# Layers of gated, normalised mixing over a 256 by 256 pair tensor

A Trainium2 kernel in raw Bass, and a series of changes to it. Each change is traced through the code, then its result is given.

The kernel keeps the activations of a 256 by 256 by 64 tensor in SBUF as `xT`, 64 tiles of T = 512 columns. For each layer a projection block writes hidden channels to DRAM, `mix` multiplies the hidden images and collects their sums, and `finish` (or `finish_out` for the last layer) normalises the products, projects them and adds them to `xT`. `Roots` makes the normalising factors: VectorE splits them into three bf16 parts in `three`, and copies on VectorE and ScalarE spread these over four planes of `spread`, which the tensor engine reads. Every phase is one block with a separate instruction stream for each engine. Order between instructions, within one engine too, comes from counted semaphores, and ring buffers are recycled by waits on the consumer's count.

## The inputs

The reference program's inputs, by name, type and shape:

~~~text
x: float32 [1, 256, 256, 64]
L0_conv_Wa1: float32 [64, 16]
L0_conv_ba1: float32 [16]
L0_conv_Wa2: float32 [64, 16]
L0_conv_ba2: float32 [16]
L0_conv_Wb1: float32 [64, 16]
L0_conv_bb1: float32 [16]
L0_conv_Wb2: float32 [64, 16]
L0_conv_bb2: float32 [16]
L0_conv_ln2_g: float32 [16]
L0_conv_ln2_b: float32 [16]
L0_conv_Wg: float32 [64, 64]
L0_conv_bg: float32 [64]
L0_conv_Wz: float32 [16, 64]
L0_conv_bz: float32 [64]
L1_conv_mask: float32 [1, 256, 256]
L1_conv_pi_w: float32 [64, 64]
L1_conv_gi_w: float32 [64, 64]
L1_conv_pi_b: float32 [64]
L1_conv_gi_b: float32 [64]
L1_conv_po_w: float32 [64, 32]
L1_conv_go_w: float32 [64, 32]
L1_conv_po_b: float32 [64]
L1_conv_go_b: float32 [64]
L1_conv_ni_w: float32 [64]
L1_conv_ni_b: float32 [64]
L1_conv_no_w: float32 [32]
L1_conv_no_b: float32 [32]
L2_conv_norm_in_w: float32 [64]
L2_conv_norm_in_b: float32 [64]
L2_conv_g_in_w: float32 [128, 64]
L2_conv_p_in_w: float32 [128, 64]
L2_conv_g_out_w: float32 [64, 64]
L2_conv_norm_out_w: float32 [64]
L2_conv_norm_out_b: float32 [64]
L2_conv_p_out_w: float32 [64, 64]
L3_conv_src_mask: float32 [1, 256]
L3_conv_norm_scale: float32 [64]
L3_conv_norm_bias: float32 [64]
L3_conv_W_left: float32 [64, 64]
L3_conv_b_left: float32 [64]
L3_conv_W_right: float32 [64, 64]
L3_conv_b_right: float32 [64]
L3_conv_W_lgate: float32 [64, 64]
L3_conv_b_lgate: float32 [64]
L3_conv_W_rgate: float32 [64, 64]
L3_conv_b_rgate: float32 [64]
L3_conv_W_ogate: float32 [64, 64]
L3_conv_b_ogate: float32 [64]
L3_conv_out_norm_scale: float32 [64]
L3_conv_out_norm_bias: float32 [64]
L3_conv_W_out: float32 [64, 64]
L3_conv_b_out: float32 [64]
~~~

## The kernel

This version passes the check below. Parts that the changes do not touch are left out, as marked.

~~~python
from contextlib import ExitStack
import numpy as np
import concourse.bass as bass
from concourse import mybir
F32 = mybir.dt.float32
BF16 = mybir.dt.bfloat16
ALU = mybir.AluOpType
ACT = mybir.ActivationFunctionType
ds = bass.ds
P = 128
N = 256
C = 64
HALF = N * N // 2
T = 512
NT = HALF // T
JP = 16
PITCH = HALF + 1024
VP = NT // 2
SB = 5
WIN = 6 * (SB - 1) + 32
K_ID, K_C64, K_C32, K_C16, K_GRP, K_SUM = 0, 128, 256, 384, 512, 640
K_EPS5 = K_SUM + 2 * WIN
K_EPS6, K_POW, K_LATER, K_SEL = K_EPS5 + 1, K_EPS5 + 2, K_EPS5 + 3, K_EPS5 + 5
SEL_IN, SEL_ROW, SEL_4 = 0, 4 * SB, 4 * SB + 32
NSEL = SEL_4 + 4 * P
K_ALL = K_SEL + NSEL
# ... lines 27 to 53 left out
def known(eng, value):
    return value if isinstance(value, int) else eng.snap(value)
def at_least(eng, sem, value):
    if not isinstance(value, int) or value > 0:
        eng.wait_ge(sem, value)
class Steps:
    def __init__(self, sem):
        self.sem, self.n = sem, 0
# ... lines 62 to 66 left out
RAW = (["w12", "wg"] + [f"wz{q}" for q in range(4)]
# ... lines 68 to 70 left out
WEIGHTS = RAW + ["zc"]
SLOT = {name: n for n, name in enumerate(WEIGHTS)}
SLOT["center"] = SLOT["w12"]
VECTORS = ["b12", "bg", "bz", "ln2_g", "ln2_b",
# ... lines 75 to 78 left out
VEC = {name: n for n, name in enumerate(VECTORS)}
FOLDS = [([f"wz{q}" for q in range(4)], ["bz"] * 4, "ln2_g", "ln2_b", K_C16),
# ... lines 81 to 85 left out
FOLDED = [(name, b, f[3]) for f in FOLDS for name, b in zip(f[0], f[1])]
BIAS = {name: n for n, (name, _, _) in enumerate(FOLDED)}
PROJECTIONS = {1: ["gi", "pi"], 2: ["g2", "p2"], 3: ["g3", "p3"]}
OUTPUT_GATE = {2: "go2", 3: "go3"}
STACKED = ["g2", "p2", "g3", "p3"]
class Core:
    def __init__(self, nc, ctx, ins, out):
        self.nc, self.ins, self.out = nc, ins, out
        self.spent = []
        def sb(name, shape, dt=F32):
            return ctx.enter_context(nc.sbuf_tensor(name, shape, dt))
# ... lines 97 to 103 left out
        self.sel = sb("sel", [P, NSEL], BF16)
        self.vec = sb("vec", [P, len(VECTORS)])
        self.bias = sb("bias", [P, len(FOLDED)])
        self.stats = sb("stats", [P, NT, 6])
        self.fold = sb("fold", [P, 16])
        flat = self.stats[:, :, :].rearrange("p n s -> p (n s)")
        self.tile_sums = flat[:, 0:2 * NT].rearrange("p (a n) -> p a n", a=2)
        self.total, self.subset = flat[:, 2 * NT:2 * NT + 2], flat[:, 2 * NT + 2:2 * NT + 4]
        self.first_tile, self.tile_stats = flat[:, 2 * NT + 6:2 * NT + 12], flat[:, 2 * NT + 12:]
        self.shift = self.fold[:, 12:13]
        self.counted_on_vector = {0: list(range(3, NT, 3)), 1: list(range(3, NT, 4)), 2: []}
        self.work = sb("work", [P, 15872])
        self.bank = [ctx.enter_context(nc.psum_tensor(f"bank{n}", [P, T], F32)) for n in range(8)]
        self.hid_d = {0: nc.dram_tensor("hidden0", (2, VP, 2, 32, T), F32).ap(),
                      1: nc.dram_tensor("hidden1", (2, VP, 2, C, T), F32).ap(),
                      2: nc.dram_tensor("hidden_rows", (2, VP, 2, P, T), F32).ap()}
        self.hid_d[3] = self.hid_d[2]
        self.products = {nq: nc.dram_tensor(f"products{nq}", (2, VP, 2, C // nq, T), F32).ap() for nq in (1, 2, 4)}
        self.gate_d = nc.dram_tensor("gate_rows", (P, PITCH), F32).ap()
    def products_of(self, nq, n):
        return self.products[nq][:, nq * n:nq * n + nq].rearrange("w v h c x -> (v h c) w x")
    def spread_factors(self, pe, nq, out, parts, k):
        if nq == 4:
            sel = self.sel[:, SEL_4 + k * P:SEL_4 + k * P + P]
            return pe.matmul(out[:, :], sel, parts, start=True, stop=True)
        n = C // nq
        for q in range(nq):
            for h in range(2):
                row = 4 * (nq * (k // 2) + q) + 2 * h + k % 2
                one = self.sel[:, SEL_ROW + row:SEL_ROW + row + 1].broadcast_to([P, n])
                first = 64 * q + n * h
                mm = pe.matmul(out[first:first + n, :], one, parts, start=True, stop=True)
        return mm
    def area(self, shape, at, dt=F32):
# ... lines 138 to 148 left out
    def sems(self, phase, names):
        if not self.spent or self.spent[-1][0] != phase:
# ... lines 151 to 153 left out
            if len(self.spent) >= 3:
                for s in self.spent[-3][1]:
                    self.nc.release_semaphore(s)
            self.spent.append((phase, []))
        found = [self.nc.alloc_semaphore(f"{phase}_{n}") for n in names.split()]
# ... lines 159 to 183 left out
def vector_layout(ins):
# ... lines 185 to 191 left out
    for name, l in layer.items():
        sides = {"b_gates": ("b_lgate", "b_rgate"), "b_values": ("b_left", "b_right")}.get(name, (name,))
        raw = np.concatenate([ins[f"{l}_conv_{side}"] for side in sides])
        v[:, VEC[name]] = np.tile(raw, P // raw.shape[0])
    return v
def begin(core):
    nc, ins, bank = core.nc, core.ins, core.bank
    KC, BUFS, BANKS, PAIRED = 16, 3, 6, 6
    LOADS, PER = N // KC, KC // 4
    AT_ZC, AT_BIAS, AT_SCALE, AT_CUTS, AT_CUTS_KEPT = 16, 20, 24, 32, 34
# ... lines 202 to 208 left out
    col = lambda name: core.vec[:, VEC[name]:VEC[name] + 1]
    def columns(names, first=0, last=None):
        at = SLOT[names[0]]
        return core.w[:, at + first:at + (last or len(names)), :].rearrange("p n m -> p (n m)")
    cuts = [(n, a, min(a + 4, len(f[0]))) for n, f in enumerate(FOLDS) for a in range(0, len(f[0]), 4)]
    cut_bank = lambda n: bank[BANKS + n % 2][:, 0:(cuts[n][2] - cuts[n][1]) * P]
    with ExitStack() as ctx:
# ... lines 216 to 221 left out
        def _(sp):
            sp.dma_start(consts[:, K_ID:K_ID + P], ins["constants"][:, K_ID:K_ID + P]).then_inc(ident_in, 16)
            for i in range(LOADS):
                at_least(sp, paired, PER * (i - BUFS + 1))
                for h in range(2):
                    sp.dma_start(xin[:, i % BUFS, h * KC * C:(h + 1) * KC * C], x[h, i]).then_inc(landed[i % BUFS], 16)
# ... lines 228 to 263 left out
        def _(dve):
            def scale():
                dve.wait_ge(bias_mm, 1)
                for names, _, scale, _, _ in FOLDS:
                    dve.tensor_scalar(columns(names), columns(names), col(scale), None, ALU.mult).then_inc(scaled, 1)
                for n, (name, b, _) in enumerate(FOLDED):
                    if b:
                        made = dve.tensor_tensor(core.bias[:, n:n + 1], bank[BANKS][:, n:n + 1], col(b), ALU.add)
                    else:
                        made = dve.tensor_copy(core.bias[:, n:n + 1], bank[BANKS][:, n:n + 1])
                    made.then_inc(bias_sb, 1)
                dve.wait_ge(zc_mm, 1)
                dve.tensor_copy(w("zc"), bank[BANKS + 1][:, 0:P]).then_inc(placed, 1)
            for t in range(NT):
                if t == AT_ZC:
                    dve.wait_ge(weights_in, 48)
                    dve.tensor_scalar(zc_t, consts[:, K_C64:K_C64 + P], col("out_norm_scale"), None,
                                      ALU.mult).then_inc(zc_made, 1)
                if t == AT_SCALE:
                    scale()
                dve.wait_ge(turned, t + 1)
                dve.bn_stats(core.stats[:, t, :], bank[t % BANKS][:, :]).then_inc(counted, 1)
        @block.scalar
        def _(act):
            act.dma_start(core.w[:, 0:len(RAW), :], ins["weights"]).then_inc(weights_in, 16)
            act.dma_start(core.vec[:, :], ins["vectors"]).then_inc(weights_in, 16)
            act.dma_start(consts[:, K_ID + P:K_ALL], ins["constants"][:, K_ID + P:K_ALL]).then_inc(weights_in, 16)
            def keep_cut(n):
                f, first, last = cuts[n]
                act.wait_ge(centred, n + 1)
                nc.scalar.copy(columns(FOLDS[f][0], first, last), cut_bank(n)).then_inc(cut_kept, 1)
            for t in range(NT):
                if t >= AT_CUTS_KEPT and t % 2 == 0 and (t - AT_CUTS_KEPT) // 2 < len(cuts):
                    keep_cut((t - AT_CUTS_KEPT) // 2)
                act.wait_ge(counted, t + 1)
                nc.scalar.copy(xT[:, :, 4 * t:4 * t + 4],
                               bank[t % BANKS][:, :].rearrange("q (k p) -> q p k", p=P)).then_inc(kept, 1)
        @block.gpsimd
        def _(pool):
            def constants():
                pool.wait_ge(ident_in, 16)
                pool.wait_ge(weights_in, 48)
                for dst, at, n in ((core.ident, K_ID, P), (core.c64, K_C64, P), (core.grp, K_GRP, P),
                                   (core.summer, K_SUM, 2 * WIN), (core.cols, K_EPS5, 5),
                                   (core.sel, K_SEL, NSEL)):
                    pool.tensor_copy(dst[:, :], consts[:, at:at + n]).then_inc(placed_p, 1)
            for t in range(NT):
                i = t // PER
                if t % PER == 0:
                    pool.wait_ge(landed[i % BUFS], 32 * (i // BUFS) + 32)
                at_least(pool, turned, t - PAIRED + 1)
                tile = xin[:, i % BUFS, :].rearrange("p (h k c) -> p k h c", h=2, k=KC)[:, t % PER * 4:t % PER * 4 + 4]
                pool.tensor_copy(xpix[:, t % PAIRED, :].rearrange("p (k h c) -> p k h c", k=4, h=2),
                                 tile).then_inc(paired, 1)
            constants()
def fold_group_norm(core, layer):
# ... lines 320 to 326 left out
    with ExitStack() as ctx:
# ... lines 328 to 378 left out
        @block.gpsimd
        def _(pool):
            pool.wait_ge(dve_s, 5 + extra)
            pool.tensor_tensor(r, gvar, core.cols[:, 2:3], ALU.pow).then_inc(pow_s, 1)
        @block.tensor
        def _(pe):
            pe.wait_ge(dve_s, 1 if layer == 0 else 2)
            pe.matmul(bank[0][:, 0:1], core.grp[:, :], mean_var[:, 0:1], start=True, stop=True).then_inc(pe_s, 1)
            pe.wait_ge(dve_s, 4 + extra)
            pe.matmul(bank[1][:, 0:1], core.grp[:, :], spread, start=True, stop=True).then_inc(pe_s, 1)
            pe.wait_ge(dve_s, 6 + extra)
            if layer == 0:
                pe.matmul(bank[2][:, 0:1], w("w12"), b, start=True, stop=True).then_inc(pe_s, 1)
                pe.matmul(bank[3][:, 0:1], w("wg"), b, start=True, stop=True).then_inc(pe_s, 1)
            else:
                pe.matmul(bank[2][:, 0:1], core.c64[:, :], b, start=True, stop=True).then_inc(pe_s, 1)
    return b12, bg, ub, gmean
def project0(core, b12):
    nc, bank, xT = core.nc, core.bank, core.xT
    PAIRS, RING, OUT = NT // 2, 4, 3
# ... lines 399 to 405 left out
    with ExitStack() as ctx:
# ... lines 407 to 410 left out
        def _(pe):
            for p in range(PAIRS):
                at_least(pe, two, p - RING + 1)
                for s in range(2):
                    for k, side in enumerate(sides):
                        t = tile(p, k)
                        made = pe.matmul(bank[2 * (p % RING) + s][side, :], wst[:, sides[s]], xT[:, t * T:t * T + T],
                                         start=True, stop=True)
                    made.then_inc(mm, 1)
        @block.scalar
        def _(act):
            def factor(p):
                if p == 0:
                    act.wait_ge(biased, 4)
                act.wait_ge(mm, 2 * p + 1)
                at_least(act, two, p - RING + 1)
                nc.scalar.activation(first[:, p % RING, :], bank[2 * (p % RING)][:, :], ACT.Identity,
                                     bias=b_of[0]).then_inc(one, 1)
            def sigmoid(p):
                act.wait_ge(two, p + 1)
                if p % 2 == 0:
                    at_least(act, stored[p // 2 % OUT], 16 * (p // 2 // OUT))
                nc.scalar.activation(hid[:, p // 2 % OUT, p % 2, :], prod[:, p % RING, :], ACT.Sigmoid).then_inc(act_s, 1)
            for p in range(PAIRS + 1):
                if p < PAIRS:
                    factor(p)
                if p:
                    sigmoid(p - 1)
        @block.vector
        def _(dve):
            for s in range(2):
                for side in sides:
                    dve.tensor_copy(b_of[s][side, :], b12[sides[s], :]).then_inc(biased, 1)
            dve.wait_ge(biased, 4)
            for p in range(PAIRS):
                dve.wait_ge(mm, 2 * p + 2)
                dve.wait_ge(one, p + 1)
                at_least(dve, act_s, p - RING + 1)
                dve.scalar_tensor_tensor(out=prod[:, p % RING, :], in0=bank[2 * (p % RING) + 1][:, :], scalar=b_of[1],
                                         in1=first[:, p % RING, :], op0=ALU.add, op1=ALU.mult).then_inc(two, 1)
        @block.sync
        def _(sp):
            for n in range(PAIRS // 2):
                sp.wait_ge(act_s, 2 * n + 2)
                dst = core.hid_d[0][:, 2 * n:2 * n + 2].rearrange("w v h m x -> (v h m) w x")
                sp.dma_start(dst, hid[:, n % OUT, :, :]).then_inc(stored[n % OUT], 16)
            for b, s in enumerate(stored):
                sp.wait_ge(s, 16 * len(range(b, PAIRS // 2, OUT)))
def project(core, layer, gate_w, value_w, ogate_w, ub, gmean):
    nc, bank, xT = core.nc, core.bank, core.xT
    stacked = ogate_w is not None
    NV = 2 if stacked else 1
    NG = 3 if stacked else 1
    PAIRS = NT // 2
    H, RP = 4, 3
    U, STAT = [bank[0], bank[1], bank[4], bank[5]], [bank[2], bank[3], bank[6], bank[7]]
    SETS_OF_ROOTS = len(STAT)
    FAC = [bank[3], bank[2]]
    GB = [bank[4], bank[5], bank[0], bank[1]] if stacked else [bank[4], bank[5]]
    VB = bank[6:8] if stacked else [bank[6], bank[7], bank[0], bank[1]]
# ... lines 471 to 492 left out
    with ExitStack() as ctx:
# ... lines 494 to 498 left out
        def _(pe):
            def two_tiles(outs, weights, movings, made):
                for out, x, first, second in ((outs[0], movings[0], lower, upper), (outs[1], movings[1], upper, lower)):
                    pe.matmul(out[first, :], weights[lower, lower], x[lower, :], start=True, stop=True)
                    pe.matmul(out[second, :], weights[upper, upper], x[upper, :], start=True,
                              stop=True).then_inc(made, 1)
            def one_half(out, name, t, half, made):
                rows = halves[half]
                for side in halves:
# ... lines 508 to 514 left out
            def mean_squares(s):
                pe.wait_ge(sq_sb, 4 * s + 4)
                for q in range(4):
                    window = WIN * (q % 2) + 6 * (SB - 1 - s % SB)
# ... lines 519 to 521 left out
            def factors(t):
# ... lines 523 to 525 left out
                if t % (4 * SB) == 0:
                    pe.wait_ge(split, 4 * x + 4)
                if t == 0:
                    pe.wait_ge(sd_sb, 2)
                at_least(pe, h_sb, t)
                for n in range(2):
# ... lines 532 to 535 left out
                    mm.then_inc(fac_mm, 1)
            def gate(t, half, n):
                if t < NT:
                    pe.wait_ge(h_sb, t + 1)
                    at_least(pe, gate_sb, n - 3)
                    one_half(GB[n % 4], gate_w, t, half, gate_mm)
            def value(t, half):
                at_least(pe, val_sb, 2 * (t - 1) + half + 1)
                one_half(VB[half], value_w, t, half, val_mm)
# ... lines 545 to 570 left out
            factors(2)
            pe.wait_ge(sq_sb, NT)
            if stacked:
                gate(0, 1, 0)
# ... lines 575 to 583 left out
        def _(act):
            def squares(s):
                at_least(act, sum_mm, s - 1)
                for q in range(4):
                    act.wait_ge(u_mm, 4 * s + q + 1)
                    nc.scalar.activation(sq[:, 4 * (s % 2) + q, :], U[q][:, :], ACT.Square, bias=ub).then_inc(sq_sb, 1)
            def root(x):
                act.wait_ge(sum_mm, last_step(x) + 1)
                at_least(act, split, 4 * x)
                nc.scalar.activation(sd, STAT[x][:, :], ACT.Sqrt, bias=eps).then_inc(sd_sb, 1)
            def sigmoid(n, name, t, column):
                act.wait_ge(gate_mm, n + 1)
                nc.scalar.activation(result(t, column), GB[n % len(GB)][:, :], ACT.Sigmoid,
                                     bias=bias(name)).then_inc(gate_sb, 1)
            def room(u):
                at_least(act, stored[u % RP], 16 * stores * (u // RP))
# ... lines 600 to 623 left out
        @block.gpsimd
        def _(pool):
            for x in range(SETS_OF_ROOTS):
                pool.wait_ge(rec_sb, x + 1)
                pool.tensor_scalar(high[:, 0, :], rec, later[0], None, ALU.mult).then_inc(split, 1)
                pool.wait_ge(split, 4 * x + 1)
                pool.tensor_tensor(rest, rec, high[:, 0, :], ALU.subtract).then_inc(split, 1)
                pool.wait_ge(split, 4 * x + 2)
                pool.tensor_scalar(high[:, 1, :], rest, later[1], None, ALU.mult).then_inc(split, 1)
                pool.wait_ge(split, 4 * x + 3)
                pool.tensor_tensor(parts[:, x, :], rest, high[:, 1, :], ALU.subtract).then_inc(split, 1)
        @block.vector
        def _(dve):
# ... lines 637 to 640 left out
            def normed(t):
# ... lines 642 to 650 left out
                dve.scalar_tensor_tensor(out=h[:, t % H, :], in0=xT[:, t * T:t * T + T], scalar=gmean,
                                         in1=FAC[t % 2][:, :], op0=ALU.subtract, op1=ALU.mult).then_inc(h_sb, 1)
            def gated(t, half=0):
                dve.wait_ge(val_mm, NV * t + half + 1)
                if stacked:
                    dve.wait_ge(gate_sb, 6 * (t // 2) + 2 * (t % 2) + 2 - half)
                else:
                    dve.wait_ge(gate_sb, t + 1)
# ... lines 659 to 679 left out
        def _(sp):
            def swapped(even, lower_odd, upper_odd, u):
                s, odd = u % RP, result(2 * u + 1, 0)
                sp.dma_start(even, result(2 * u, 0)).then_inc(stored[s], 16)
                for to, rows in ((lower_odd, upper), (upper_odd, lower)):
                    sp.dma_start(to, odd[rows, :]).then_inc(stored[s], 16)
            def store(u):
                at, s = 2 * u * T, u % RP
                if not stacked:
                    sp.wait_ge(val_sb, 2 * u + 2)
                    even, odd = (core.hid_d[1][n, u] for n in range(2))
                    swapped(even.rearrange("h c x -> (h c) x"), odd[0], odd[1], u)
                    return
                sp.wait_ge(gate_sb, 6 * u + 6)
                if swap_gate:
                    gates = core.gate_d[:, at:at + 2 * T]
                    swapped(gates[:, 0:T], gates[lower, T:2 * T], gates[upper, T:2 * T], u)
                else:
                    sp.dma_start(core.gate_d[:, at:at + 2 * T], res[:, s, 0, :]).then_inc(stored[s], 16)
                sp.wait_ge(val_sb, 4 * u + 4)
                for half in range(2):
                    sp.dma_start(core.hid_d[layer][:, u, half].rearrange("w c x -> c w x"),
                                 res[:, s, half + 1, :].rearrange("c (w x) -> c w x", w=2)).then_inc(stored[s], 16)
            for u in range(PAIRS):
                store(u)
            for s in range(RP):
                sp.wait_ge(stored[s], 16 * stores * len(range(s, PAIRS, RP)))
def make_mask(core, layer, mask, mask_t):
    nc = core.nc
    with ExitStack() as ctx:
        landed, rep, made = core.sems(f"mask{layer}", "landed rep made")
        block = ctx.enter_context(nc.Block())
        if layer == 1:
            @block.sync
            def _(sp):
                sp.dma_start(mask, core.ins["L1_conv_mask"].rearrange("a (p e) k -> p (a e) k", e=2)).then_inc(landed, 16)
            @block.tensor
            def _(pe):
                pe.wait_ge(landed, 16)
                for kk in range(2):
                    for r in range(2):
                        mm = pe.transpose(core.bank[0][:, kk * N + r * P:kk * N + r * P + P],
                                          mask[:, r, kk * P:kk * P + P], core.ident[:, :])
                mm.then_inc(rep, 1)
            @block.vector
            def _(dve):
                dve.wait_ge(rep, 1)
                dve.tensor_copy(mask_t, core.bank[0][:, :]).then_inc(made, 1)
                dve.wait_ge(made, 1)
# ... lines 729 to 734 left out
        def _(sp):
            sp.dma_start(mcol, m.rearrange("a (p e) -> p (a e)", e=2)).then_inc(landed, 16)
            sp.dma_start(m1[0:1, :], m).then_inc(landed, 16)
        @block.tensor
        def _(pe):
            pe.wait_ge(landed, 32)
            pe.wait_ge(made, 1)
            pe.matmul(core.bank[1][:, 0:N], ones[0:1, :], m1[0:1, :], start=True, stop=True).then_inc(rep, 1)
        @block.vector
        def _(dve):
            dve.memset(ones[0:1, :], 1.0).then_inc(made, 1)
            dve.wait_ge(landed, 32)
            dve.tensor_tensor(msq, mcol, mcol, ALU.mult).then_inc(made, 1)
            dve.wait_ge(rep, 1)
            for k in range(2):
                dve.tensor_scalar(mask[:, k, :], core.bank[1][:, 0:N], mcol[:, k:k + 1], None,
                                  ALU.mult).then_inc(made, 1)
def mix(core, layer, part, channels, offsets, turns, z_row, cz, mask, mask_t, sums):
    nc, bank = core.nc, core.bank
    s1, s2 = sums
    shift, msq = core.fold[:, 11:12], core.fold[:, 8:10]
    LOAD = 4
    X = 2 * N
    nturn = sum(turns)
    masked_turn, masked_load, row_mask = layer == 1 and nturn == 2, layer == 1 and nturn == 0, layer == 3
    zs, at = core.area([4, X], 4 * X)
    ab, at = core.area([4 * LOAD, X], at)
    sq, at = core.area([2, X], at)
    if nturn:
        tt, at = core.area([4, X], at)
    image = core.hid_d[layer]
    zdst = core.products[C // cz]
    def source(first, n):
        return image[:, :, :, first:first + n, :].rearrange("w v h m x -> (v h) w (m x)")
    def to_source(ap):
        return ap.rearrange("p m x -> p (m x)")
    TB = [[bank[0], bank[1]], [bank[2], bank[3]]]
    ZB = [bank[4], bank[5]]
    with ExitStack() as ctx:
        (masked_a, masked_b, turn_mm, ta_sb, tb_sb, z_mm, z_sb, sq_sb, s1_sb, s2_sb, begun, shifted) = core.sems(
            f"mix{layer}{part}", "masked_a masked_b turn_mm ta_sb tb_sb z_mm z_sb sq_sb s1_sb s2_sb begun shifted")
        single = core.sems(f"mix{layer}{part}", " ".join(f"single{c}" for c in range(LOAD)))
        landed = core.sems(f"mix{layer}{part}", "in0 in1")
        stored = core.sems(f"mix{layer}{part}", "st0 st1")
        t_sb = (ta_sb, tb_sb)
        block = ctx.enter_context(nc.Block())
        def slots(o, g):
            first = (g % 2 * 2 + o) * LOAD
            return ab[:, first:first + LOAD, :]
        def loaded(o, c):
            return slots(o, c // LOAD)[:, c % LOAD, :]
# ... lines 786 to 796 left out
        def _(sp):
            for c in range(LOAD):
                for o in range(2):
                    sp.dma_start(to_source(slots(o, 0)[:, c:c + 1, :]), source(offsets[o] + c, 1)).then_inc(single[c], 16)
            for g in range(1, channels // LOAD):
                if nturn == 2:
                    at_least(sp, turn_mm, 2 * LOAD * (g - 1))
                else:
                    at_least(sp, z_mm, LOAD * (g - 1))
                for o in range(2):
                    first = offsets[o] + g * LOAD
                    sp.dma_start(to_source(slots(o, g)), source(first, LOAD)).then_inc(landed[g % 2], 16)
            if layer == 1 and part == 0:
                for s in stored:
                    sp.wait_ge(s, 16 * (channels // 4))
# ... lines 812 to 854 left out
        def _(act):
            def turned(c):
                if turns[0] and not masked_turn:
                    act.wait_ge(turn_mm, nturn * c + 1)
                    at_least(act, z_mm, c - 1)
                    nc.scalar.copy(turned_to(0, c), TB[0][c % 2][:, :]).then_inc(ta_sb, 1)
            def out(c):
                act.wait_ge(z_mm, c + 1)
                if c % 2 == 0:
                    at_least(act, stored[c // 2 % 2], 16 * (c // 4))
                at_least(act, s1_sb, c - 3)
                nc.scalar.copy(zs[:, c % 4, :], ZB[c % 2][:, :]).then_inc(z_sb, 1)
            def square(c):
                if part == 0 and c == 0:
                    act.wait_ge(shifted, 2)
                at_least(act, s2_sb, c - 1)
                nc.scalar.activation(sq[:, c % 2, :], ZB[c % 2][:, :], ACT.Square, bias=shift).then_inc(sq_sb, 1)
            def store(c):
                at = c - 1 + z_row
                act.wait_ge(z_sb, c + 1)
                act.dma_start(zdst[:, :, :, at:at + 2, :].rearrange("w v h c x -> (v h) w (c x)"),
                              zs[:, (c - 1) % 4:(c - 1) % 4 + 2, :].rearrange("p c x -> p (c x)")
                              ).then_inc(stored[c // 2 % 2], 16)
            def finished(c):
                out(c)
                square(c)
                if c % 2:
                    store(c)
            for c in range(channels):
                turned(c)
                if c:
                    finished(c - 1)
            finished(channels - 1)
        @block.vector
        def _(dve):
# ... lines 890 to 915 left out
            def summed(c):
                dve.wait_ge(z_sb, c + 1)
                if part == 0 and c == 0:
                    dve.tensor_reduce(shift, zs[:, 0, :], axis=mybir.AxisListType.X, op=ALU.add).then_inc(shifted, 1)
                    dve.wait_ge(shifted, 1)
                    dve.tensor_scalar(shift, shift, -1.0 / X, None, ALU.mult).then_inc(shifted, 1)
                at_least(dve, s1_sb, c)
                dve.tensor_tensor(s1, s1, zs[:, c % 4, :], ALU.add).then_inc(s1_sb, 1)
                dve.wait_ge(sq_sb, c + 1)
                at_least(dve, s2_sb, c)
                dve.tensor_tensor(s2, s2, sq[:, c % 2, :], ALU.add).then_inc(s2_sb, 1)
# ... lines 927 to 940 left out
class Roots:
    def __init__(self, core, layer, cz, mask, sums, spread, at):
        X = 2 * N
        self.core, self.layer, self.cz, self.spread = core, layer, cz, spread
        self.s1, self.s2 = sums
        self.mask = mask.rearrange("p h k -> p (h k)")
        self.root, at = core.area([X], at)
        self.var, at = core.area([X], at)
        self.rec, at = core.area([X], at)
        self.three, at = core.area([3, X], at, BF16)
        self.squared, self.ready, self.rooted, self.split, self.first, self.others, self.steps = core.sems(
            f"last{layer}", "squared ready rooted split first others steps")
    def on_scalar(self, act):
        core = self.core
        eps = core.cols[:, 1:2] if self.layer == 3 else core.cols[:, 0:1]
        core.nc.scalar.activation(self.root, self.s1, ACT.Square, scale=1.0 / self.cz,
                                  bias=core.fold[:, 11:12]).then_inc(self.squared, 1)
        core.nc.scalar.activation(core.fold[:, 14:15], core.cols[:, 0:1], ACT.Sqrt)
        act.wait_ge(self.ready, 1)
        core.nc.scalar.activation(self.root, self.var, ACT.Sqrt, bias=eps).then_inc(self.rooted, 1)
        for n in range(3):
            act.wait_ge(self.split, n + 1)
            for q in range(1, 4):
                core.nc.scalar.copy(self.spread[32 * n:32 * n + 32, q, :],
                                    self.three[32 * q:32 * q + 32, n, :]).then_inc(self.others, 1)
    def on_vector(self, dve):
        step = Steps(self.steps)
        var, rec, three = self.var, self.rec, self.three
        def then(ins):
            step.done(ins)
            step.wait(dve)
        dve.memset(self.spread[96:128, :, :], 0.0).then_inc(self.first, 1)
        dve.wait_ge(self.squared, 1)
        then(dve.scalar_tensor_tensor(out=var, in0=self.s2, scalar=1.0 / self.cz, in1=self.root, op0=ALU.mult,
                                      op1=ALU.subtract))
        if self.layer == 3:
            then(dve.tensor_tensor(var, var, self.mask, ALU.mult))
            then(dve.tensor_tensor(var, var, self.mask, ALU.mult))
        dve.tensor_scalar(var, var, 0.0, None, ALU.max).then_inc(self.ready, 1)
        dve.wait_ge(self.rooted, 1)
        then(dve.reciprocal(rec, self.root))
        if self.layer == 3:
            then(dve.tensor_tensor(rec, rec, self.mask, ALU.mult))
        dve.tensor_copy(three[:, 0, :], rec).then_inc(self.split, 1)
        dve.wait_ge(self.split, 1)
        then(dve.tensor_tensor(var, rec, three[:, 0, :], ALU.subtract))
        dve.tensor_copy(three[:, 1, :], var).then_inc(self.split, 1)
        dve.wait_ge(self.split, 2)
        dve.tensor_tensor(three[:, 2, :], var, three[:, 1, :], ALU.subtract).then_inc(self.split, 1)
        for n in range(3):
            if n == 2:
                dve.wait_ge(self.split, 3)
            dve.tensor_copy(self.spread[32 * n:32 * n + 32, 0, :], three[0:32, n, :]).then_inc(self.first, 1)
    def wait_spread(self, pe, q):
        if q == 0:
            pe.wait_ge(self.first, 4)
        else:
            pe.wait_ge(self.others, 6 + q)
def finish(core, layer, nq, bg, mask, sums, products_out):
    nc, bank, xT = core.nc, core.bank, core.xT
    cz = C // nq
    UNITS, IN, RING, LAG = NT // nq, 3, 4, 4
    per_quadrant = UNITS // 4
    out_w = {0: [f"wz{q}" for q in range(4)], 1: ["po0", "po1"], 2: ["pout"]}[layer]
    stored_gate = layer == 2
    counts_on_vector = core.counted_on_vector[layer]
    FAC, GB, OB = bank[0:2], bank[2:4], bank[4:8]
    term, at = core.area([RING, T], 0)
    z, at = core.area([IN, 2, T], 4 * T)
    gate, at = core.area([IN, 2, T] if stored_gate else [RING, T], at)
    spread, at = core.area([4, T], at, BF16)
    squares, at = core.area([2, T], at)
    w = lambda name: core.w[:, SLOT[name], :]
    bias = lambda name: core.bias[:, BIAS[name]:BIAS[name] + 1]
    out_b = bias(out_w[0])
    gate_b = bg if layer == 0 else bias("go0") if layer == 1 else None
    tile = lambda t: 2 * nq * (t // nq // 2) + t // nq % 2 + 2 * (t % nq)
    columns = lambda t: xT[:, tile(t) * T:tile(t) * T + T]
    own_rows = lambda q: slice(q * 2 * cz, (q + 1) * 2 * cz)
    with ExitStack() as ctx:
# ... lines 1021 to 1027 left out
        def _(sp):
            for s, n in products_out:
                sp.wait_ge(s, n)
            for i in range(UNITS // 2):
                b = i % IN
                at_least(sp, out_mm, 2 * nq * (i - IN + 1))
                sp.dma_start(z[:, b, :, :], core.products_of(nq, i)).then_inc(landed[b], 16)
                if stored_gate:
                    at_least(sp, term_sb, 2 * (i - IN + 1))
                    sp.dma_start(gate[:, b, :, :].rearrange("p j t -> p (j t)"),
                                 core.gate_d[:, 2 * i * T:2 * i * T + 2 * T]).then_inc(gates_in[b], 16)
        @block.tensor
        def _(pe):
            def factor(s):
                if s >= UNITS:
                    return
                x, k = s // per_quadrant, s % per_quadrant
                if k == 0:
                    roots.wait_spread(pe, x)
                at_least(pe, zn_sb, s - 1)
                core.spread_factors(pe, nq, FAC[s % 2], spread[:, x, :], k).then_inc(fac_mm, 1)
            def gate_product(t, weights, moving):
                at_least(pe, gate_sb, t - 1)
                pe.matmul(GB[t % 2][:, :], weights, moving, start=True, stop=True).then_inc(gate_mm, 1)
            def out_product(t, moving):
                at_least(pe, term_sb, t - 3)
                r = own_rows(t % nq)
                pe.matmul(OB[t % 4][:, :], w(out_w[t % nq])[r, :], moving[r, :], start=True, stop=True).then_inc(out_mm, 1)
            def unit(s):
                tiles = range(nq * s, nq * s + nq)
                moving = z[:, s // 2 % IN, s % 2, :]
                if layer == 0:
                    for t in tiles[0:2]:
                        gate_product(t, w("wg"), columns(t))
                pe.wait_ge(zn_sb, s + 1)
                if layer == 1:
                    for t in tiles:
                        r = own_rows(t % nq)
                        gate_product(t, w(f"go{t % nq}")[r, :], moving[r, :])
                for t in tiles:
                    out_product(t, moving)
                if layer == 0:
                    for t in tiles[2:4]:
                        gate_product(t, w("wg"), columns(t))
            factor(0)
            for s in range(UNITS):
                factor(s + 1)
                unit(s)
        @block.scalar
        def _(act):
            def gated(t):
                act.wait_ge(gate_mm, t + 1)
                at_least(act, term_sb, t - RING + 1)
                nc.scalar.activation(gate[:, t % RING, :], GB[t % 2][:, :], ACT.Sigmoid, bias=gate_b).then_inc(gate_sb, 1)
            def square_sum(t):
                if t in counts_on_vector:
                    return
                act.wait_ge(x_sb, t + 1)
                if t == 0:
                    act.wait_ge(shifted, 3)
                    act.wait_ge(counted, 1)
                n = t - sum(c < t for c in counts_on_vector)
                at_least(act, sq_sb, n - 1)
                nc.scalar.activation(squares[:, n % 2, :], columns(t), ACT.Square, bias=core.shift,
                                     accum_out=core.tile_sums[:, 1, t:t + 1]).then_inc(sq_sb, 1)
            roots.on_scalar(act)
            for t in range(NT + LAG):
                if t < NT and not stored_gate:
                    gated(t)
                if t >= LAG:
                    square_sum(t - LAG)
        @block.gpsimd
        def _(pool):
            for t in range(NT):
                pool.wait_ge(term_sb, t + 1)
                pool.tensor_tensor(columns(t), columns(t), term[:, t % RING, :], ALU.add).then_inc(x_sb, 1)
        @block.vector
        def _(dve):
            def first_shift():
                dve.wait_ge(x_sb, 1)
                dve.bn_stats(core.first_tile, columns(0)).then_inc(shifted, 1)
                dve.wait_ge(shifted, 1)
                dve.bn_aggr(core.total, core.first_tile).then_inc(shifted, 1)
                dve.wait_ge(shifted, 2)
                dve.tensor_scalar(core.shift, core.total[:, 0:1], -1.0, None, ALU.mult).then_inc(shifted, 1)
            def statistics(t):
                if t in counts_on_vector:
                    n = counts_on_vector.index(t)
                    dve.wait_ge(x_sb, t + 1)
                    dve.bn_stats(core.tile_stats[:, 6 * n:6 * n + 6], columns(t)).then_inc(counted, 1)
            def normed(s):
                if s >= UNITS:
# ... lines 1120 to 1150 left out
def finish_out(core, mask, sums, products_out):
    nc, bank, xT = core.nc, core.bank, core.xT
    KC = 8
    PAIRS = NT // 2
    TERMS, RES, IN = 6, 4, 3
    FAC, GB, OB, TR = bank[0:2], bank[2:4], bank[4:6], bank[6:8]
# ... lines 1157 to 1165 left out
    with ExitStack() as ctx:
# ... lines 1167 to 1174 left out
        def _(sp):
            def load(u):
                b = u % IN
                at_least(sp, cen_mm, 2 * (u - IN) + 2)
                sp.dma_start(z[:, b, :, :], core.products_of(1, u)).then_inc(landed[b], 16)
                at_least(sp, term_sb, 2 * (u - IN) + 2)
                sp.dma_start(gate[:, b, :, :].rearrange("p j t -> p (j t)"),
                             core.gate_d[:, u * 2 * T:u * 2 * T + 2 * T]).then_inc(gates_in[b], 16)
            for s, n in products_out:
                sp.wait_ge(s, n)
            for u in range(PAIRS):
                load(u)
        @block.tensor
        def _(pe):
# ... lines 1189 to 1193 left out
            def factors(u):
                q, j = 2 * u // JP, 2 * u % JP
                if j == 0:
                    roots.wait_spread(pe, q)
                at_least(pe, zn_sb, 2 * u)
                for n in range(2):
                    core.spread_factors(pe, 1, FAC[n], spread[:, q, :], j + n).then_inc(fac_mm, 1)
            def centre(u):
                pe.wait_ge(zn_sb, 2 * u + 2)
# ... lines 1203 to 1228 left out
        def _(act):
            def biased(u):
                for t in (2 * u, 2 * u + 1):
                    act.wait_ge(out_mm, t + 1)
                    nc.scalar.activation(term[:, t % TERMS, :], OB[t % 2][:, :], ACT.Identity,
                                         bias=vec("b_out")).then_inc(y_sb, 1)
            def keep(u):
                r = u % RES
                at_least(act, stored[r], 32 * (u // RES))
                to = res[:, r, :].rearrange("p (h k c) -> p h k c", h=2, k=KC)
                for half in range(2):
                    act.wait_ge(turn_mm, 2 * u + half + 1)
                    nc.scalar.copy(to[:, :, 4 * half:4 * half + 4, :],
                                   TR[half][:, :].rearrange("p (k h c) -> p h k c", k=4, h=2)).then_inc(kept, 1)
                act.wait_ge(kept, 2 * u + 2)
                for h in range(2):
                    act.dma_start(dst[h, u], res[:, r, h * KC * C:(h + 1) * KC * C]
                                  ).then_inc(stored[r], 16)
            roots.on_scalar(act)
            for u in range(1, PAIRS + 3):
                if u <= PAIRS:
                    biased(u - 1)
                if u >= 3:
                    keep(u - 3)
            for r in range(RES):
                act.wait_ge(stored[r], 32 * (PAIRS // RES))
        @block.gpsimd
        def _(pool):
            for t in range(NT):
                x = xT[:, t * T:t * T + T]
                pool.wait_ge(y_sb, t + 1)
                pool.tensor_tensor(x, x, term[:, t % TERMS, :], ALU.add).then_inc(x_sb, 1)
        @block.vector
        def _(dve):
            def normed(u):
                dve.wait_ge(landed[u % IN], 16 * (u // IN) + 16)
                for n in range(2):
                    zt = z[:, u % IN, n, :]
                    dve.wait_ge(fac_mm, 2 * u + n + 1)
                    dve.tensor_tensor(zt, FAC[n][:, :], zt, ALU.mult).then_inc(zn_sb, 1)
            def gated(u):
                dve.wait_ge(gates_in[u % IN], 16 * (u // IN) + 16)
                for n in range(2):
                    t = 2 * u + n
                    dve.wait_ge(cen_mm, t + 1)
                    at_least(dve, x_sb, t - TERMS + 1)
                    dve.scalar_tensor_tensor(out=term[:, t % TERMS, :], in0=GB[n][:, :], scalar=vec("out_norm_bias"),
                                             in1=gate[:, u % IN, n, :], op0=ALU.add, op1=ALU.mult).then_inc(term_sb, 1)
            roots.on_vector(dve)
            normed(0)
            for u in range(PAIRS):
                if u + 1 < PAIRS:
                    normed(u + 1)
                gated(u)
# ... lines 1283 to 1308 left out
def kernel(**inputs):
# ... lines 1310 to 1315 left out
    for name, a in {**used, "weights": weight_layout(inputs), "vectors": vector_layout(inputs),
# ... lines 1317 to 1319 left out
        ins[name] = nc.dram_tensor(f"in_{name}", a.shape, mybir.dt.from_np(a.dtype), kind="ExternalInput").ap()
    out = nc.dram_tensor("out", (1, N, N, C), F32, kind="ExternalOutput").ap()
# ... lines 1322 to 1325 left out
~~~

## The check

Each version is built for the chip and then run in the instruction-level simulator with its race detector on. The run must end, and the outputs must be finite and agree with the reference within bounds. A version can fail by a data race (a PSUM bank conflict among them), a semaphore race, a deadlock, NaN or inf, wrong values, a read of memory that it has not written, or a refusal by the build. The simulator fills memory that was never written with NaN and refuses most reads of bytes that still belong to an earlier tile.

## Change 1, to the kernel above

~~~diff
--- before.py
+++ after.py
@@ -995,7 +995,7 @@
         if q == 0:
             pe.wait_ge(self.first, 4)
         else:
-            pe.wait_ge(self.others, 6 + q)
+            pe.wait_ge(self.others, 3 * q)
 def finish(core, layer, nq, bg, mask, sums, products_out):
     nc, bank, xT = core.nc, core.bank, core.xT
     cz = C // nq
~~~

The change turns the count of `others` that `wait_spread` awaits for quadrants 1 to 3 from `6 + q` into `3 * q`. Two things are to be checked: whether `3 * q` increments of `others`, in the order of the loops in `on_scalar`, cover all three row blocks of `spread[:, q, :]`, and whether the memset of `spread[96:128, :, :]` is ordered before the matmuls that read those planes.

`on_scalar` runs `for n in range(3)` outside `for q in range(1, 4)`, and each copy raises `others` by one. The increments come as n = 0 for planes 1, 2 and 3, then n = 1, then n = 2. Plane q gets its rows 32 to 63 with increment 3 + q and its rows 64 to 95 with increment 6 + q. `3 * q` gives 3, 6 and 9, so only plane 3 is complete at its count.

In layer 2 `out_w` has one entry, so nq is 1, `UNITS` is 64 and `per_quadrant` is 16. `factor(16)` awaits `others` at 3, and its matmuls read all 128 partitions of `spread[:, 1, :]`. All branches with `gate_product` need layer 0 or 1, so after `factor(0)` the tensor engine's other waits here are `zn_sb` and `term_sb`, which count no copy. The fourth and seventh copies race with the read.

The memset raises `first` once and the plane 0 copies raise it three times. `factor(0)` awaits 4 before any matmul, so rows 96 to 127 are ordered. Plane 1 is not.

Verdict: it fails with a data race.

Result: the version failed with a data race.

~~~text
RaceCondition: Single-core race (core 0)
READ(work) without proper synchronization with prior op WRITE(work) which is Activation instruction #1139, but this READ is only synchronized with Activation instructions through #1138.
Prior Instruction I-13494 : ACT TensorCopy wait:S[last2_split]>=2 out=[dt.bfloat16@work_set+1032704:[[31744, 32], [1, 512]]] in=[dt.bfloat16@work_set+1039872:[[31744, 32], [1, 512]]]  update:S[last2_others]++1
Current Instruction I-13191 :  PE Matmult wait:S[last2_zn_sb]>=15 out=[dt.float32@bank0_set:[[512, 64], [1, 512]]] in=[dt.bfloat16@work_set+16896:[[31744, 128], [1, 512]], dt.bfloat16@sel_set+20:[[564, 128], [0, 64]]] start_tensor_calc=True stop_tensor_calc=True tile_size=(128, 64) tile_position=(0, 0) 
~~~

## Change 2, to the kernel above

~~~diff
--- before.py
+++ after.py
@@ -991,11 +991,17 @@
             if n == 2:
                 dve.wait_ge(self.split, 3)
             dve.tensor_copy(self.spread[32 * n:32 * n + 32, 0, :], three[0:32, n, :]).then_inc(self.first, 1)
+    def on_gpsimd(self, pool):
+        for q in range(1, 4):
+            for n in range(3):
+                pool.wait_ge(self.split, n + 1)
+                pool.tensor_copy(self.spread[32 * n:32 * n + 32, q, :],
+                                 self.three[32 * q:32 * q + 32, n, :]).then_inc(self.others, 1)
     def wait_spread(self, pe, q):
         if q == 0:
             pe.wait_ge(self.first, 4)
         else:
-            pe.wait_ge(self.others, 6 + q)
+            pe.wait_ge(self.others, 3 * q)
 def finish(core, layer, nq, bg, mask, sums, products_out):
     nc, bank, xT = core.nc, core.bank, core.xT
     cz = C // nq
@@ -1098,6 +1104,7 @@
                     square_sum(t - LAG)
         @block.gpsimd
         def _(pool):
+            roots.on_gpsimd(pool)
             for t in range(NT):
                 pool.wait_ge(term_sb, t + 1)
                 pool.tensor_tensor(columns(t), columns(t), term[:, t % RING, :], ALU.add).then_inc(x_sb, 1)
~~~

The change adds `on_gpsimd`, which copies `three` into `spread` plane by plane, calls it in `finish`, and makes `wait_spread` await `3 * q`. Two things are to be checked: whether `others` at `3 * q` means a complete plane `q` in both `finish` and `finish_out`, and whether all writes to `spread` by `on_scalar` and `on_gpsimd` are ordered against each other and the matmuls' reads.

In `finish` two engines now raise `others`, nine times each: `on_scalar` with n outside q, `on_gpsimd` with q outside n. A value of 3 can be ScalarE's three copies for n = 0, with rows 32 to 95 of plane 1 unwritten. In `finish_out` the Pool block does not call `on_gpsimd`, so ScalarE's order stands alone and 3 is exactly that state. The count means a complete plane 1 in neither block.

ScalarE's first copy writes `spread[0:32, 1, :]` from `three[32:64, 0, :]` after `split` at 1. Pool's first copy writes the same rows from the same source after the same count. VectorE raises `split`, and neither copying engine waits on `others`, so the two writes are unordered.

This race is met first, in layer 0 at `split` 1. Any read of plane 1 follows `factor(0)`, which awaits `first` at 4 and thereby `split` at 3. Both copies carry equal bf16 values, so the double write alone would not spoil a chip's bytes, but the check refuses it.

Verdict: it fails with a data race.

Result: the version failed with a data race.

~~~text
RaceCondition: Single-core race (core 0)
WRITE(work) without proper synchronization with prior op WRITE(work) which is Activation instruction #197, but this WRITE is only synchronized with Activation instructions through #196.
Prior Instruction I-2387 : ACT TensorCopy wait:S[last0_split]>=1 out=[dt.bfloat16@work_set+14848:[[31744, 32], [1, 512]]] in=[dt.bfloat16@work_set+1037312:[[31744, 32], [1, 512]]]  update:S[last0_others]++1
Current Instruction I-2718 :  PL TensorCopy wait:S[last0_split]>=1 out=[dt.bfloat16@work_set+14848:[[31744, 32], [1, 512]]] in=[dt.bfloat16@work_set+1037312:[[31744, 32], [1, 512]]]  update:S[last0_others]++1
~~~

## Change 3, to the kernel above

~~~diff
--- before.py
+++ after.py
@@ -1086,9 +1086,7 @@
                 if t == 0:
                     act.wait_ge(shifted, 3)
                     act.wait_ge(counted, 1)
-                n = t - sum(c < t for c in counts_on_vector)
-                at_least(act, sq_sb, n - 1)
-                nc.scalar.activation(squares[:, n % 2, :], columns(t), ACT.Square, bias=core.shift,
+                nc.scalar.activation(squares[:, t % 2, :], columns(t), ACT.Square, bias=core.shift,
                                      accum_out=core.tile_sums[:, 1, t:t + 1]).then_inc(sq_sb, 1)
             roots.on_scalar(act)
             for t in range(NT + LAG):
~~~

The change removes the `sq_sb` wait from `square_sum` and picks the slot of `squares` by `t % 2` instead of `n % 2`. Two things are to be checked: whether two activations that write the same slot of `squares` are ordered without that wait, and whether each `accum_out` column of `tile_sums` is still complete and counted in `sq_sb` before it is read.

In layer 0 `counted_on_vector` starts at tile 3, so ScalarE squares tiles 0, 1 and 2. With `t % 2`, tiles 0 and 2 both write `squares[:, 0, :]`. With LAG = 4 the queue holds sigmoids 0 to 4, square 0, sigmoid 5, square 1, sigmoid 6, square 2. Square 2 waits for `x_sb` at 3, the Pool adds of tiles 0 to 2. Sigmoid 6 waits for `gate_mm` at 7, and `gate_product(6)` waited for `gate_sb` at 5, sigmoid 4, which stands ahead of square 0.

None of these waits names `sq_sb`, the semaphore that square 0 raises. The Trainium skill's ScalarE page says that back-to-back ACTIVATEs overlap, so queue order is no completion. The two writes of slot 0 are unordered, a data race. No printed line reads `squares`, so a chip would lose no sum by it; the race detector still refuses it.

The sums go to `core.tile_sums[:, 1, t:t + 1]`, one column per t, and `sq_sb` still rises once for each activation, 43 times in layer 0. That place stands.

Verdict: it fails with a data race.

Result: the version failed with a data race.

~~~text
RaceCondition: Single-core race (core 0)
WRITE(work) without proper synchronization with prior op WRITE(work) which is Activation instruction #211, but this WRITE is only synchronized with Activation instructions through #210.
Prior Instruction I-2412 : ACT Activation wait:S[last0_counted]>=1 out=[dt.float32@work_set+8192:[[15872, 128], [1, 512]], dt.float32@stats_set+64:[[384, 128], [1, 1]]] in=[dt.float32@xT_set:[[32768, 128], [1, 512]], dt.float32@fold_set+12:[[16, 128], [1, 1]], 1, 0] func=ActivationFunctionType.Square  update:S[last0_sq_sb]++1
[cut]
~~~

## Change 4, to the kernel above

~~~diff
--- before.py
+++ after.py
@@ -116,7 +116,7 @@
         self.bank = [ctx.enter_context(nc.psum_tensor(f"bank{n}", [P, T], F32)) for n in range(8)]
         self.hid_d = {0: nc.dram_tensor("hidden0", (2, VP, 2, 32, T), F32).ap(),
                       1: nc.dram_tensor("hidden1", (2, VP, 2, C, T), F32).ap(),
-                      2: nc.dram_tensor("hidden_rows", (2, VP, 2, P, T), F32).ap()}
+                      2: nc.dram_tensor("hidden_rows", (P, 2 * HALF + 1024), F32).ap()}
         self.hid_d[3] = self.hid_d[2]
         self.products = {nq: nc.dram_tensor(f"products{nq}", (2, VP, 2, C // nq, T), F32).ap() for nq in (1, 2, 4)}
         self.gate_d = nc.dram_tensor("gate_rows", (P, PITCH), F32).ap()
@@ -698,8 +698,9 @@
                     sp.dma_start(core.gate_d[:, at:at + 2 * T], res[:, s, 0, :]).then_inc(stored[s], 16)
                 sp.wait_ge(val_sb, 4 * u + 4)
                 for half in range(2):
-                    sp.dma_start(core.hid_d[layer][:, u, half].rearrange("w c x -> c w x"),
-                                 res[:, s, half + 1, :].rearrange("c (w x) -> c w x", w=2)).then_inc(stored[s], 16)
+                    first = (2 * u + half) * 2 * T
+                    sp.dma_start(core.hid_d[layer][:, first:first + 2 * T],
+                                 res[:, s, half + 1, :]).then_inc(stored[s], 16)
             for u in range(PAIRS):
                 store(u)
             for s in range(RP):
@@ -765,9 +766,11 @@
     image = core.hid_d[layer]
     zdst = core.products[C // cz]
     def source(first, n):
+        if layer >= 2:
+            return image[first:first + n, 0:2 * HALF].rearrange("m (p x) -> p m x", x=X)
         return image[:, :, :, first:first + n, :].rearrange("w v h m x -> (v h) w (m x)")
     def to_source(ap):
-        return ap.rearrange("p m x -> p (m x)")
+        return ap if layer >= 2 else ap.rearrange("p m x -> p (m x)")
     TB = [[bank[0], bank[1]], [bank[2], bank[3]]]
     ZB = [bank[4], bank[5]]
     with ExitStack() as ctx:
~~~

The change stores `hidden_rows` as one long row per channel and adapts the store in `project` and the load in `mix` for layers 2 and 3. Two things are to be checked: whether the columns written from `first` in `store` reach the partitions that `source` assigns by `(p x)`, and whether the shapes from `source` and `to_source` agree for loads of one channel and of `LOAD` channels.

`store` runs u from 0 to 31 and half over 0 and 1, and writes 1024 columns from `first`, which is 1024(2u + half). Inside a piece the column is 512w + x. The 64 pieces fill columns 0 to 65535, exactly `0:2 * HALF`, and `source` reads none of the last 1024 columns. `source` splits by `x=X`, 512, into 128 runs, so a pixel reaches partition 4u + 2half + w. The old load flattened `(v h) w`, 64 by 2 rows, to 4v + 2h + w, the same partition.

A load of one channel fills `slots(o, 0)[:, c:c + 1, :]`, shape [128, 1, 512], and `source(first, 1)` has that shape. A load of LOAD = 4 fills `slots(o, g)`, [128, 4, 512], again the shape of `source(first, LOAD)`. The SBUF side steps partitions in dim 0 only.

Each half still issues one DMA that adds 16 to `stored[s]`, so the closing waits of `project` cover every store. Layers 0 and 1 keep their own tensors and the old branches.

Verdict: it passes the check.

Result: the version passed the check.

## Change 5, on top of change 4

~~~diff
--- before.py
+++ after.py
@@ -961,11 +961,6 @@
         core.nc.scalar.activation(core.fold[:, 14:15], core.cols[:, 0:1], ACT.Sqrt)
         act.wait_ge(self.ready, 1)
         core.nc.scalar.activation(self.root, self.var, ACT.Sqrt, bias=eps).then_inc(self.rooted, 1)
-        for n in range(3):
-            act.wait_ge(self.split, n + 1)
-            for q in range(1, 4):
-                core.nc.scalar.copy(self.spread[32 * n:32 * n + 32, q, :],
-                                    self.three[32 * q:32 * q + 32, n, :]).then_inc(self.others, 1)
     def on_vector(self, dve):
         step = Steps(self.steps)
         var, rec, three = self.var, self.rec, self.three
@@ -994,11 +989,17 @@
             if n == 2:
                 dve.wait_ge(self.split, 3)
             dve.tensor_copy(self.spread[32 * n:32 * n + 32, 0, :], three[0:32, n, :]).then_inc(self.first, 1)
+    def on_gpsimd(self, pool):
+        for q in range(1, 4):
+            for n in range(3):
+                pool.wait_ge(self.split, n + 1)
+                pool.tensor_copy(self.spread[32 * n:32 * n + 32, q, :],
+                                 self.three[32 * q:32 * q + 32, n, :]).then_inc(self.others, 1)
     def wait_spread(self, pe, q):
         if q == 0:
             pe.wait_ge(self.first, 4)
         else:
-            pe.wait_ge(self.others, 6 + q)
+            pe.wait_ge(self.others, 3 * q)
 def finish(core, layer, nq, bg, mask, sums, products_out):
     nc, bank, xT = core.nc, core.bank, core.xT
     cz = C // nq
@@ -1089,9 +1090,7 @@
                 if t == 0:
                     act.wait_ge(shifted, 3)
                     act.wait_ge(counted, 1)
-                n = t - sum(c < t for c in counts_on_vector)
-                at_least(act, sq_sb, n - 1)
-                nc.scalar.activation(squares[:, n % 2, :], columns(t), ACT.Square, bias=core.shift,
+                nc.scalar.activation(squares[:, t % 2, :], columns(t), ACT.Square, bias=core.shift,
                                      accum_out=core.tile_sums[:, 1, t:t + 1]).then_inc(sq_sb, 1)
             roots.on_scalar(act)
             for t in range(NT + LAG):
@@ -1257,6 +1256,7 @@
                 act.wait_ge(stored[r], 32 * (PAIRS // RES))
         @block.gpsimd
         def _(pool):
+            roots.on_gpsimd(pool)
             for t in range(NT):
                 x = xT[:, t * T:t * T + T]
                 pool.wait_ge(y_sb, t + 1)
~~~

The change moves the `spread` copies from `on_scalar` to `on_gpsimd`, called in `finish_out`, awaits `3 * q` in `wait_spread`, and drops the `sq_sb` wait in `square_sum`. Two things are to be checked: whether successive writes to one slot of `squares` are ordered without that wait, and whether `others` is raised to the awaited count in every block whose tensor engine calls `wait_spread`.

In layer 0 ScalarE squares tiles 0, 1 and 2, since `counted_on_vector` starts at 3. Slot `t % 2` sends tiles 0 and 2 to `squares[:, 0, :]`. Between those two squares the queue holds sigmoid 5, square 1 and sigmoid 6, whose waits are on `gate_mm`, `term_sb` and `x_sb`. `gate_mm` at 7 rests on `gate_sb` at 5, the sigmoid of tile 4, queued ahead of square 0. `x_sb` at 3 counts Pool adds. `sq_sb` reports square 0, and no wait here names it. The second write of slot 0 is unordered against the first, a data race. No printed line reads `squares`, so a chip would keep its sums.

`others` is now raised by `on_gpsimd` alone, and only `finish_out` calls it. In `finish` layer 0, `factor(4)` awaits 3 while the count stays at 0, a second fault that would deadlock. `factor(4)` comes after `unit(2)`, so products for 12 tiles are issued before it, while square 2 and what is queued ahead of it need three adds (`x_sb` at 3) and seven gate products. The race is met first.

Verdict: it fails with a data race.

Result: the version failed with a data race.

~~~text
RaceCondition: Single-core race (core 0)
WRITE(work) without proper synchronization with prior op WRITE(work) which is Activation instruction #202, but this WRITE is only synchronized with Activation instructions through #201.
Prior Instruction I-2400 : ACT Activation wait:S[last0_counted]>=1 out=[dt.float32@work_set+8192:[[15872, 128], [1, 512]], dt.float32@stats_set+64:[[384, 128], [1, 1]]] in=[dt.float32@xT_set:[[32768, 128], [1, 512]], dt.float32@fold_set+12:[[16, 128], [1, 1]], 1, 0] func=ActivationFunctionType.Square  update:S[last0_sq_sb]++1
[cut]
~~~
